# A change to a kernel

A Trainium2 kernel in raw Bass. Each change is traced through the code before it is run; then its result is given, and at the end why.

## The inputs

From the reference program:

~~~python
kernel_name = 'mk_xattn_ffn_d1_seqx_r8_d8a6bd'
~~~

The reference program's inputs, by name, type and shape:

~~~text
x: float32 [4, 512, 128]
ctx_1024: float32 [4, 154, 128]
mask_SxS2_ik0: int32 [512, 154]
L0_xattn_Wq: float32 [128, 128]
L0_xattn_bq: float32 [128]
L0_xattn_Wk: float32 [128, 128]
L0_xattn_bk: float32 [128]
L0_xattn_Wv: float32 [128, 128]
L0_xattn_bv: float32 [128]
L0_xattn_Wo: float32 [128, 128]
L0_xattn_bo: float32 [128]
L0_ffn_Wg: float32 [128, 16]
L0_ffn_W1: float32 [16, 128, 256]
L0_ffn_b1: float32 [16, 256]
L0_ffn_W11: float32 [16, 128, 256]
L0_ffn_b11: float32 [16, 256]
L0_ffn_W2: float32 [16, 256, 128]
L0_ffn_b2: float32 [16, 128]
L0_ffn_Ws1: float32 [128, 512]
L0_ffn_bs1: float32 [512]
L0_ffn_Ws11: float32 [128, 512]
L0_ffn_bs11: float32 [512]
L0_ffn_Ws2: float32 [512, 128]
L0_ffn_bs2: float32 [128]
~~~

## The kernel

This version passes the check below. Parts that the changes do not touch are left out, as marked.

~~~python
from contextlib import ExitStack
import concourse.bass as bass
from concourse import mybir
ALU = mybir.AluOpType
ACT = mybir.ActivationFunctionType
AX = mybir.AxisListType
F32 = mybir.dt.float32
F32R = mybir.dt.float32r
BF16 = mybir.dt.bfloat16
I32 = mybir.dt.int32
U32 = mybir.dt.uint32
P = 128
B, S, D = 4, 512, 128
# ... lines 14 to 18 left out
NE, H = 16, 256
NX = 18
NT = B * S // P
QT = S // P
TOK = B * S
# ... lines 24 to 26 left out
TILES = 2 * TOK // P + NE
SLOTS = TILES * P
RUN = TILES - 1
SETTLED = NE + 2 * (TOK - S) // P
PIECES = tuple((QT * c, QT) for c in range(B - 1)) + ((NT - QT, QT // 2), (NT - QT // 2, QT // 2))
GROUPS = (0, 4, 5, 1, 6, 7, 2, 8, 9, 3, 10, 11)
FILL = 8
XW = D + 2
# ... lines 35 to 53 left out
V_END = 16
CW = SKP + P
WE = 2 * H + 2 * D
WB = 2 * H + 4
WU = WB + D
RP = 5
RW = 8
# ... lines 61 to 66 stand in the diff
    def then(self, ins):
        self.k += 1
        ins.then_inc(self.sem, 1)
        self.eng.wait_ge(self.sem, self.i * self.per + (self.base + self.k))
    def enter(self, i, per, first):
        self.base, self.i, self.per, self.k = self.base + self.k - first * per, i, per, 0
    def leave(self, end):
        assert self.k == self.per, (self.k, self.per)
        self.base, self.i, self.per, self.k = self.base + end * self.per, 0, 0, 0
def reach(eng, sem, i, per, k):
    if isinstance(i, int) and i * per + k <= 0:
        return
    eng.wait_ge(sem, i * per + k)
# ... lines 80 to 85 left out
def build(nc, x, ctx_t, wq, wk, wv, wo, mask_q, mask_k, bias_cols, bv_rows, bo_rows, bs_rows, wg,
          w_shared, w_up, w_down, consts, out):
    stack = ExitStack()
    with stack:
# ... lines 90 to 93 left out
        slot_dram = nc.dram_tensor("slot_rows", (SLOTS, XW), F32, kind="Internal").ap()
        result_dram = nc.dram_tensor("result_rows", (SLOTS + 2 * TOK, D), F32, kind="Internal").ap()
# ... lines 96 to 98 left out
        xs = sb("xs", [P, NT, D])
        x_hi, x_lo = sb("x_hi", [P, TOK], F32R), sb("x_lo", [P, TOK], F32R)
# ... lines 101 to 115 left out
        on_t = sb("on_t", [P, S])
# ... lines 117 to 119 left out
        bsr = sb("bsr", [P, D])
        wg_s, wg_hl = sb("wg_s", [P, NE]), sb("wg_hl", [P, 2 * NE], F32R)
        w_raw = sb("w_raw", [P, 2, WE])
        up_b, one_b = sb("up_b", [P, P], BF16), sb("one_b", [P, P], BF16)
        w = sb("w", [P, 2, 2, 2 * H], F32R)
        wd = sb("wd", [P, NE, 2 * D])
        wr = sb("wr", [P, NE, WU])
        y_b = sb("y_b", [P, 2, D])
# ... lines 128 to 130 left out
        bor = sa("bor", [P, D])
        wo_s, bvr, ctx_s = sa("wo_s", [P, D]), sa("bvr", [P, D]), sa("ctx_s", [P, B, CW])
        identb = sa("identb", [P, P], BF16)
        mq_b, mk_b = sa("mq_b", [P, QT, SKM], BF16), sa("mk_b", [P, S], BF16)
        wq_hi, wq_lo = sa("wq_hi", [P, NG * P], F32R), sa("wq_lo", [P, NG * P], F32R)
        wk_hi, wk_lo = sa("wk_hi", [P, NG * P], F32R), sa("wk_lo", [P, NG * P], F32R)
        wv_hi, wv_lo = sa("wv_hi", [P, D], F32R), sa("wv_lo", [P, D], F32R)
# ... lines 138 to 144 left out
        v_all = sa("v_all", [P, 2, D])
        q_part, qs = sa("q_part", [P, 2, S], F32R), sa("qs", [P, NG, S], F32R)
# ... lines 147 to 149 left out
        wq_raw, wk_raw, wv_raw = ss("wq_raw", [P, NG * P]), ss("wk_raw", [P, NG * P]), ss("wv_raw", [P, D])
        mq_raw, mk_raw = ss("mq_raw", [P, QT, SK], I32), ss("mk_raw", [P, S], I32)
        setup.close()
        pf = sa("pf", [P, RP, S])
        o_s = sa("o_s", [P, S])
        rinv = sa("rinv", [P, QT, HG])
        on = sa("on", [P, QT, D])
# ... lines 157 to 162 left out
        e_s, e_h = sb("e_s", [P, 2, H]), sb("e_h", [P, RH, H])
        yo = sb("yo", [P, RO, D])
        xo = sb("xo", [P, NT, 2, D])
        f_s, f_h = sb("f_s", [P, 2, S]), sb("f_h", [P, RF, S])
        ps = stack.enter_context(nc.psum_tensor("ps", [P, 8, 512], F32))
        Q_, M_, KS_, ST_, O_, T_ = 0, 1, 2, 4, 6, 7
        AB_, SUM_ = 2, (0, 6)
        def key_bank(b, m):
            return M_ if b == 0 and m == 0 else Q_
        TX_, A_, B_, Y_ = 0, 2, 4, 6
        (ld_x, ld_c, ld_w, ld_m, ld_ctx, ld_b, zeroed, dve_step, cleared, scanned, consts_done, whi_done, ln_var, ln_std, ln_step, normed, turned_mm, turned_hi, turned_lo, lgt_mm,
         xn_done, xt_done, xhi_done, xlo_done, ctx_hi_done, ctx_split, k_mm,
         k_part_done, k_stack_done, ks_done, ksl_done, v_mm, v_done, rinv_done, vx_done, vl_done, q_mm,
         q_part_done, qs_done, smax_mm, max_done, mt_mm, qmax_done, st_mm, exp_done, pv_mm, os_done, ot_mm,
         on_done, ont_mm, ont_done, x1_mm, x1_done, w_split, lg_done, ex_in, ex_done, copied, sel_done,
         rank_mm, rank_read, slots_done, sent, tile_known, te_summed, te_mm, a_mm, b_mm, silu_done, h_done, w2_mm,
         x2_done, tx_mm, xgt_done, meta_done, gate_mm, lin_mm, esilu_done, eh_done,
         ey_mm, yo_done, out_done, stored, ld_wk, ld_wq, ld_xr, ld_cr, ld_wr, pool_cleared, bias_done, wlo_done, scaled, routing_set, wk_split, biased, w_kept, y_summed, ld_d, ln_eps, half_set, kl_picked, bo_added, q_half, qs_half, mpad_done, q_first) = (sem(n) for n in (
            "ld_x ld_c ld_w ld_m ld_ctx ld_b zeroed dve_step cleared scanned "
            "consts_done whi_done ln_var ln_std ln_step normed turned_mm turned_hi turned_lo lgt_mm "
# ... lines 183 to 185 left out
            "w_split lg_done ex_in ex_done copied sel_done rank_mm rank_read slots_done sent tile_known te_summed te_mm a_mm b_mm "
            "silu_done h_done w2_mm x2_done tx_mm xgt_done meta_done "
            "gate_mm lin_mm esilu_done eh_done ey_mm yo_done out_done stored ld_wk ld_wq ld_xr ld_cr ld_wr pool_cleared bias_done wlo_done scaled routing_set wk_split biased w_kept y_summed ld_d ln_eps half_set kl_picked bo_added q_half qs_half mpad_done q_first").split())
# ... lines 189 to 191 left out
        ld_r = [sem(f"ld_r{i}") for i in range(len(PIECES))]
# ... lines 193 to 199 left out
        def _(sp):
            sp.dma_start(xs[:, 0:QT, :], x[:, 0:QT, :]).then_inc(ld_x, 16)
# ... lines 202 to 210 left out
            sp.dma_start(xs[:, QT:NT, :], x[:, QT:NT, :]).then_inc(ld_xr, 16)
# ... lines 212 to 214 left out
            for e in range(2):
                sp.dma_start(w_raw[:, e, :], w_shared[e, :, :]).then_inc(ld_f[e], 16)
# ... lines 217 to 222 left out
            rows = slot_dram.rearrange("(g j p) n -> g p j n", p=P, j=4)
            def load_rows(g):
# ... lines 225 to 227 left out
                sp.dma_start(xg[:, g % 2, :, :], rows[GROUPS[g]]).then_inc(ld_g[g % 2], 16)
            ring = [n for n in range(RUN) if block_of(n) >= NE]
            def load_weights(d):
                n = block_of(ring[d])
                e = sp.value_load(te[0:1, n:n + 1], min_val=0, max_val=NE - 1)
                if d >= RW:
                    sp.wait_ge(yo_done, ring[d - RW] + 1)
# ... lines 235 to 249 left out
            for n in range(RUN):
# ... lines 251 to 256 left out
            def load_results(i):
                t, count = PIECES[i]
                sp.dma_start(xo[:, t:t + count, :, :], pairs[:, t:t + count, :, :]).then_inc(ld_r[i], 16)
# ... lines 260 to 263 left out
            for r in range(RO):
                sp.wait_ge(returned[r], (RUN - r + RO - 1) // RO * 16)
            for i in range(B - 1, len(PIECES)):
                load_results(i)
            for i, (t, count) in enumerate(PIECES):
                sp.wait_ge(out_done, i + 1)
                sp.dma_start(out[:, t:t + count, :], xs[:, t:t + count, :]).then_inc(stored, 16)
            sp.wait_ge(zeroed, 16)
            sp.wait_ge(stored, 16 * len(PIECES))
        @block.vector
        def _(dve):
            chain = Chain(dve, dve_step)
            link = chain.then
            def statistics(tiles, rows):
                for t, row in zip(tiles, rows):
                    last = dve.bn_stats(bn[:, t, :], row)
                return last
            def block_statistics(c):
                tiles = range(QT * c, QT * c + QT)
                link(statistics(tiles, (xs[:, t, :] for t in tiles)))
# ... lines 284 to 286 left out
            def scales(cols):
                dve.wait_ge(ln_std, 2)
                dve.scalar_tensor_tensor(out=nmr[:, cols], in0=mv[:, cols, 0], scalar=-1.0, in1=rstd[:, cols],
                                         op0=ALU.mult, op1=ALU.mult).then_inc(scaled, 1)
            def norm_block(c):
                dve.wait_ge(ln_std, 1)
                for t in range(QT):
                    last = dve.tensor_scalar(xn_b[:, t, :], xs[:, t, :], mv[:, t, 0:1], rstd[:, t:t + 1],
# ... lines 295 to 298 left out
            def batch_statistics(b, nb):
                reach(dve, x1_done, b, 1, nb + 1)
                statistics(range(QT), (batch_rows(b, nb, q) for q in range(QT))).then_inc(ln_step, 1)
                reach(dve, ln_step, b, 1, nb + 1)
                for q in range(QT):
                    last = dve.bn_aggr(mv[:, q, :], bn[:, q, :])
                last.then_inc(ln_var, 1)
            def batch_norm(b, nb):
                reach(dve, ln_std, b, 1, nb + 3)
                reach(dve, turned_lo, b, 1, nb)
                reach(dve, copied, b, 1, nb)
                for q in range(QT):
                    last = dve.tensor_scalar(xn_b[:, q, :], batch_rows(b, nb, q), mv[:, q, 0:1], rstd[:, q:q + 1],
                                             ALU.subtract, ALU.mult)
                last.then_inc(normed, 1)
            def batch_low(b, nb):
                reach(dve, turned_hi, b, 1, nb + 1)
                tok = bass.ds((b + nb) * S, S)
                dve.tensor_tensor(x_lo[:, tok], ps[:, T_, :], x_hi[:, tok].bitcast(F32), ALU.subtract).then_inc(turned_lo, 1)
# ... lines 318 to 321 left out
            def read_logits(b):
# ... lines 323 to 326 left out
                dve.tensor_tensor(lg[:, tiles, :], parts[:, :, 1, :], lg[:, tiles, :], ALU.add).then_inc(lg_done, 1)
            def pick(b, step):
                tiles = range(QT * b, QT * b + QT)
                cols = slice(QT * b, QT * b + QT)
# ... lines 331 to 346 left out
                else:
                    dve.tensor_tensor(sel[:, cols, :], one1[:, cols, :], one2[:, cols, :], ALU.add).then_inc(sel_done, 1)
                    dve.tensor_tensor(m2[:, cols].unsqueeze(2), top[:, :, 1:2], top[:, :, 0:1], ALU.subtract).then_inc(ex_in, 1)
            def gates(b):
                dve.wait_ge(ex_done, b + 1)
                tiles = slice(QT * b, QT * b + QT)
                for k, side in enumerate((-0.5, 0.5)):
                    dve.tensor_scalar(xr[k][:, tiles, D:D + 1], four(ex, b).unsqueeze(2), side, 0.5, ALU.mult, ALU.add)
            def per_row(v):
                return v.unsqueeze(1).to_broadcast([P, QT, NE])
            def slots(b, step):
                tiles = slice(QT * b, QT * b + QT)
                if step == 0:
                    dve.wait_ge(routing_set, 6)
                    dve.wait_ge(rank_mm, b + 1)
                    link(dve.tensor_tensor(cum[:, b + 1, :], ps[:, M_, QT * NE:QT * NE + NE], cum[:, b, :], ALU.add))
                    dve.tensor_tensor(rank[:, :, :], ps[:, M_, 0:QT * NE].rearrange("p (t e) -> p t e", e=NE),
                                      per_row(cum[:, b, :]), ALU.add).then_inc(rank_read, 1)
                elif step == 1:
                    link(dve.tensor_scalar(full_up[:, :], cum[:, b + 1, :], 1.0, float(P - 1), ALU.max, ALU.add))
                    link(dve.tensor_scalar(full_up[:, :], full_up[:, :], 7, None, ALU.logical_shift_right))
                    link(dve.tensor_copy(nb[:, b + 1, :], full_up[:, :]))
                elif step == 2:
                    link(dve.tensor_tensor(delta[:, b, :], nb[:, b + 1, :], nb[:, b, :], ALU.subtract))
                    dve.tensor_tensor_scan(end[:, b, :], delta[:, b, :], zero[:, 0:NE],
                                           end[:, b - 1, NE - 1:NE] if b else float(NE), ALU.add, ALU.add).then_inc(scanned, 1)
                    dve.wait_ge(rank_read, b + 1)
                    link(dve.tensor_tensor(piece[:, :, :], rank[:, :, :], per_row(thr[:, b, :]), ALU.is_ge))
                    dve.wait_ge(scanned, b + 1)
                    link(dve.tensor_tensor(q_new[:, b, :], end[:, b, :], nb[:, b + 1, :], ALU.subtract))
                elif step == 3:
                    link(dve.tensor_tensor(q_jump[:, b, :], q_new[:, b, :], q_last[:, b, :], ALU.subtract))
                    link(dve.tensor_tensor(piece[:, :, :], piece[:, :, :], per_row(q_jump[:, b, :]), ALU.mult))
                    link(dve.tensor_tensor(piece[:, :, :], piece[:, :, :], per_row(q_last[:, b, :]), ALU.add))
                    link(dve.scalar_tensor_tensor(out=rank[:, :, :], in0=piece[:, :, :], scalar=float(P),
                                                  in1=rank[:, :, :], op0=ALU.mult, op1=ALU.add))
                else:
                    for k, one in enumerate((one1, one2)):
                        link(dve.tensor_tensor(scr2[:, tiles, :], one[:, tiles, :], rank[:, :, :], ALU.mult))
                        link(dve.tensor_reduce(slot_f[:, k, tiles], scr2[:, tiles, :], AX.X, ALU.add))
                    dve.tensor_copy(slot[:, :, tiles], slot_f[:, :, tiles]).then_inc(slots_done, 1)
            def next_blocks(b):
                dve.tensor_scalar(thr[:, b + 1, :], nb[:, b + 1, :], float(P), None, ALU.mult)
                link(dve.scalar_tensor_tensor(out=q_step[:, :], in0=delta[:, b, :], scalar=0.0, in1=q_jump[:, b, :],
                                              op0=ALU.is_gt, op1=ALU.mult))
                link(dve.tensor_tensor(q_last[:, b + 1, :], q_last[:, b, :], q_step[:, :], ALU.add))
            def tile_experts():
                link(dve.tensor_scalar(past[:, :, :], end[:, :, :], cst[:, C_ROW:C_ROW + 1], None, ALU.is_le))
                link(dve.tensor_reduce(te_part[:, :], past[:, :, :], AX.X, ALU.add))
                link(dve.scalar_tensor_tensor(out=te_one[:, 0:B], in0=past[:, :, NE - 1], scalar=-float(NE), in1=te_part[:, :],
                                              op0=ALU.mult, op1=ALU.add))
                dve.tensor_reduce(te_col[:, :], te_one[:, :], AX.X, ALU.add).then_inc(te_summed, 1)
            def low_block(c):
                dve.wait_ge(xhi_done, c + 1)
                dve.tensor_tensor(x_lo[:, c * S:(c + 1) * S], ps[:, T_, :],
                                  x_hi[:, c * S:(c + 1) * S].bitcast(F32), ALU.subtract).then_inc(xlo_done, 1)
# ... lines 403 to 410 left out
            def low_weights(count, hi, lo, raw):
                dve.wait_ge(whi_done, count)
# ... lines 413 to 437 left out
            def key_stack(b, m):
# ... lines 439 to 441 left out
                dve.scalar_tensor_tensor(out=k_stack[:, m % 2, :], in0=ps[:, key_bank(b, m), 0:SKP],
                                         scalar=vec[:, V_BK + m % 4:V_BK + m % 4 + 1], in1=k_part[:, m % 2, :].bitcast(F32),
                                         op0=ALU.add, op1=ALU.subtract).then_inc(k_stack_done, 1)
            def q_stack(b, m):
                reach(dve, q_part_done, b, 4, m + 1)
                reach(dve, st_mm, b, 20, 5 * m + 5 - 20)
                dve.scalar_tensor_tensor(out=qs[:, m % 4, :], in0=ps[:, Q_, :],
                                         scalar=vec[:, V_BQ + m % 4:V_BQ + m % 4 + 1], in1=q_part[:, m % 2, :].bitcast(F32),
                                         op0=ALU.add, op1=ALU.subtract).then_inc(qs_done, 1)
            def first_queries():
                for i in range(2):
                    cols = slice(S // 2 * i, S // 2 * i + S // 2)
# ... lines 454 to 457 left out
                    last = dve.scalar_tensor_tensor(out=qs[:, 0, cols], in0=ps[:, (Q_, O_)[i], cols], scalar=vec[:, V_BQ:V_BQ + 1],
                                                    in1=q_part[:, 0, cols].bitcast(F32), op0=ALU.add, op1=ALU.subtract)
                    last.then_inc((qs_half, qs_done)[i], 1)
            def row_max(b, m, step):
                a = step % 2
                for i in range(2):
                    reach(dve, smax_mm, b, 32, 8 * m + 2 * step + i + 1)
                    dve.tensor_reduce(mpad[:, m % 2, step // 2 * 2 + i, 96 + 2 * a:98 + 2 * a],
# ... lines 466 to 477 left out
            def value_rows(b, nb):
# ... lines 479 to 481 left out
                dve.tensor_tensor(v_all[:, :, :], ps[:, M_, 0:2 * D].rearrange("p (a n) -> p a n", a=2),
                                  bvr[:, :].unsqueeze(1).to_broadcast([P, 2, D]), ALU.add).then_inc(v_done, 1)
            def add_attention(b, nb):
# ... lines 485 to 488 left out
                dve.tensor_tensor(xs[:, tiles, :], ps[:, T_, :].rearrange("p (q d) -> p q d", q=QT), xs[:, tiles, :],
                                  ALU.add).then_inc(x1_done, 1)
            def batch(b):
                last = b == B - 1
                for g in range(NG):
# ... lines 494 to 496 left out
                    if b == 0 and g == 1:
                        scales(slice(QT, NT))
# ... lines 499 to 506 left out
                    if g == 0 and b >= 2:
                        slots(b - 2, 0)
# ... lines 509 to 516 left out
                    if g == 0 and b >= 2:
                        slots(b - 2, 1)
                    if g == 1 and b:
                        add_attention(b, -1)
                        batch_statistics(b, -1)
                    if g == 2 and b:
                        batch_low(b, -1)
                    if next2:
                        q_stack(b, g + 2)
                    if g == 3 and last:
                        for step in range(1, 4):
                            pick(b - 1, step)
# ... lines 529 to 536 left out
                    if g == 0 and b >= 2:
                        slots(b - 2, 2)
                        slots(b - 2, 3)
                    if g == 2 and b >= 2:
                        gates(b - 2)
                        slots(b - 2, 4)
                        next_blocks(b - 2)
                    if next2:
                        row_max(b, g + 2, 0)
                    if g == 1 and b:
                        batch_norm(b, -1)
# ... lines 548 to 564 left out
            def linear_half(k):
                u = k % 4
                dve.wait_ge(b_mm, k + 1)
                dve.wait_ge(silu_done, k + 1)
                if k >= RF:
                    dve.wait_ge(w2_mm, QT * ((k - RF) // 4) + QT)
                dve.scalar_tensor_tensor(out=f_h[:, k % RF, :], in0=ps[:, AB_ + 2 * (k % 2) + 1, :],
                                         scalar=vec[:, V_B11 + u:V_B11 + u + 1], in1=f_s[:, k % 2, :],
                                         op0=ALU.add, op1=ALU.mult).then_inc(h_done, 1)
            def add_shared(c):
                dve.wait_ge(w2_mm, QT * c + QT)
                rows = xs[:, QT * c:QT * c + QT, :]
                dve.tensor_tensor(rows, ps[:, SUM_[c % 2], :].rearrange("p (q d) -> p q d", q=QT), rows,
                                  ALU.add).then_inc(x2_done, 1)
            def publish_tiles():
                dve.wait_ge(te_mm, 1)
# ... lines 581 to 624 stand in the diff
                dve.tensor_copy(gate[:, cols].unsqueeze(2), xg[:, g % 2, :, D:D + 1])
                dve.tensor_tensor(dest[:, cols].unsqueeze(2), xg[:, g % 2, :, D + 1:D + 2],
                                  cst[:, C_SPARE + 4 * g:C_SPARE + 4 * g + 4].unsqueeze(2),
                                  ALU.max).then_inc(meta_done, 1)
            def hidden(n):
                dve.wait_ge(lin_mm, n + 1)
                if n >= RH:
                    dve.wait_ge(ey_mm, n - RH + 1)
                for c in range(2):
                    dve.wait_ge(esilu_done, 2 * n + c + 1)
                    cols = slice(P * c, P * c + P)
                    dve.scalar_tensor_tensor(out=e_h[:, n % RH, cols], in0=ps[:, B_ + n % 2, cols],
                                             scalar=up_weights(n)[:, 2 * H + 2 + c:2 * H + 3 + c], in1=e_s[:, n % 2, cols],
                                             op0=ALU.add, op1=ALU.mult).then_inc(eh_done, 1)
            def result(n):
# ... lines 640 to 643 left out
                dve.tensor_tensor(y_b[:, n % 2, :], ps[:, Y_ + n % 2, 0:D], up_weights(n)[:, WB:WB + D],
                                  ALU.add).then_inc(y_summed, 1)
                dve.wait_ge(y_summed, n + 1)
                dve.tensor_scalar(yo[:, n % RO, :], y_b[:, n % 2, :], gate[:, n:n + 1], None,
                                  ALU.mult).then_inc(yo_done, 1)
            meta(0)
            for n in range(RUN + 2):
                if n < RUN:
                    hidden(n)
                if n >= 2:
# ... lines 654 to 664 stand in the diff
                reach(pool, k_stack_done, b, 4, m + 1)
                reach(pool, st_mm, b, 20, 5 * m + 5 - 20)
                for j in range(HG):
                    pool.tensor_scalar(ks[:, HG * (m % 4) + j, :], k_stack[:, m % 2, :],
                                       cst[:, C_SELM + j:C_SELM + j + 1],
                                       cst[:, C_SELO + j:C_SELO + j + 1], ALU.mult, ALU.add).then_inc(ks_done, 1)
                reach(pool, ksl_done, b, 4, m)
# ... lines 672 to 675 left out
                pool.tensor_tensor(ksl[:, m % 4, :, :], kl_part[:, :, :],
                                   cst[:, C_LAST:C_LAST + HG * 32].rearrange("p (j i) -> p j i", j=HG),
                                   ALU.add).then_inc(ksl_done, 1)
# ... lines 679 to 681 left out
            def values(b, m):
                reach(pool, v_done, b, 1, m // 4 + 1)
                reach(pool, pv_mm, b, 20, 5 * m + 5 - 20)
                cols = slice(32 * (m % 4), 32 * (m % 4) + 32)
                pool.tensor_copy(vx[:, HG * (m % 4):HG * (m % 4) + HG, 0:DK],
                                 v_all[:, 0, cols].rearrange("p (h d) -> p h d", d=DK)).then_inc(vx_done, 1)
                pool.tensor_tensor(vl[:, m % 4, :, 0:DK],
                                   v_all[:, 1, cols].rearrange("p (j d) -> p j d", d=DK),
                                   cst[:, C_QUAD:C_QUAD + HG].unsqueeze(2).to_broadcast([P, HG, DK]),
                                   ALU.mult).then_inc(vl_done, 1)
            def split_weights(e):
                pool.wait_ge(ld_f[e], 16)
                pool.tensor_copy(w[:, e, 0, :], w_raw[:, e, 0:2 * H]).then_inc(w_split, 1)
                pool.wait_ge(w_split, 2 * e + 1)
                pool.tensor_tensor(w[:, e, 1, :], w_raw[:, e, 0:2 * H], w[:, e, 0, :].bitcast(F32), ALU.subtract).then_inc(w_split, 1)
            def inverse_std(count, cols):
                pool.tensor_scalar(var[:, cols], mv[:, cols, 1], EPS, None, ALU.add).then_inc(ln_eps, 1)
                pool.wait_ge(ln_eps, count)
                pool.tensor_tensor(rstd[:, cols], var[:, cols], half[:, cols], ALU.pow).then_inc(ln_std, 1)
            def batch_inverse_std(b, nb):
                reach(pool, ln_var, b, 1, nb + 3)
                inverse_std(b + nb + 3, slice(0, QT))
# ... lines 704 to 712 left out
            def routing_constants():
# ... lines 714 to 717 left out
                for k in range(2):
                    pool.tensor_copy(xr[k][:, :, D + 1:D + 2],
                                     cst[:, C_DEST + NT * k:C_DEST + NT * k + NT].unsqueeze(2)).then_inc(routing_set, 1)
            def batch(b):
                last = b == B - 1
                for g in range(NG):
                    if b == 0 and g == 3:
                        pool.wait_ge(ld_wr, 32)
                        pool.wait_ge(xn_done, B)
                        pool.dma_start(xs[:, :, :], bor[:, :].unsqueeze(1).to_broadcast([P, NT, D]),
                                       accum_op=ALU.add).then_inc(bo_added, 16)
                    if b == 1 and g == 1:
                        pool.wait_ge(ld_b, 16)
                        pool.wait_ge(ld_d, 32)
                        pool.dma_start(wr[:, :, WB:WB + D], bsr[:, :].unsqueeze(1).to_broadcast([P, NE, D]),
                                       accum_op=ALU.add).then_inc(biased, 16)
# ... lines 734 to 743 left out
                    if b == 0 and g == 0:
                        pool.wait_ge(ln_var, 2)
                        inverse_std(2, slice(QT, NT))
# ... lines 747 to 758 left out
            inverse_std(1, slice(0, QT))
# ... lines 760 to 774 left out
            for n in range(RUN):
                pool.wait_ge(yo_done, n + 1)
# ... lines 777 to 780 left out
        def _(act):
            def batch_high(b, nb):
                reach(act, turned_mm, b, 1, nb + 1)
                act.activation(x_hi[:, bass.ds((b + nb) * S, S)], ps[:, T_, :], ACT.Copy).then_inc(turned_hi, 1)
# ... lines 785 to 791 left out
            def norm_rows(c):
                act.wait_ge(scaled, 1)
                act.wait_ge(xt_done, c)
                for q in range(QT):
                    t = QT * c + q
                    last = act.activation(xn_b[:, q, :], xs[:, t, :], ACT.Identity, bias=nmr[:, t:t + 1],
                                          scale=rstd[:, t:t + 1])
                last.then_inc(xn_done, 1)
            def high_block(c):
                act.wait_ge(xt_done, c + 1)
                act.activation(x_hi[:, c * S:(c + 1) * S], ps[:, T_, :], ACT.Copy).then_inc(xhi_done, 1)
# ... lines 803 to 840 left out
            def batch(b):
                last = b == B - 1
                for g in range(NG):
# ... lines 844 to 864 left out
                    if g == 2 and b:
                        batch_high(b, -1)
# ... lines 867 to 877 left out
            def first_queries():
                for i in range(2):
                    act.wait_ge((q_first, q_mm)[i], 1)
                    cols = slice(S // 2 * i, S // 2 * i + S // 2)
                    act.activation(q_part[:, 0, cols], ps[:, (Q_, O_)[i], cols], ACT.Identity, bias=mbq[:, 0:1],
# ... lines 883 to 902 left out
            def silu(k):
                u = k % 4
                act.wait_ge(a_mm, k + 1)
                reach(act, h_done, 0, 0, k - 1)
                act.activation(f_s[:, k % 2, :], ps[:, AB_ + 2 * (k % 2), :], ACT.Silu,
                               bias=vec[:, V_B1 + u:V_B1 + u + 1]).then_inc(silu_done, 1)
            outputs(B - 1, NG - 1)
            silu(0)
            turned_outputs(B - 1, 0)
# ... lines 912 to 925 stand in the diff
                if g >= 2:
                    act.wait_ge(lin_mm, 4 * (g - 1))
                act.activation(x_t[:, g % 2, :], ps[:, TX_ + g % 2, :], ACT.Copy).then_inc(xgt_done, 1)
            def silu_tile(n):
                act.wait_ge(gate_mm, n + 1)
                for c in range(2):
                    if n >= 2:
                        act.wait_ge(eh_done, 2 * (n - 2) + c + 1)
                    cols = slice(P * c, P * c + P)
                    act.activation(e_s[:, n % 2, cols], ps[:, A_ + n % 2, cols], ACT.Silu,
                                   bias=up_weights(n)[:, 2 * H + c:2 * H + c + 1]).then_inc(esilu_done, 1)
            x_group(0)
            for n in range(RUN):
# ... lines 939 to 944 stand in the diff
                pe.matmul(out_ap, w_hi_ap, m_hi_ap, start=start, stop=False)
                pe.matmul(out_ap, w_hi_ap, m_lo_ap, start=False, stop=False)
                return pe.matmul(out_ap, w_lo_ap, m_hi_ap, start=False, stop=stop)
            def turn_block(c):
                pe.wait_ge(xn_done, c + 1)
                if c >= 2:
# ... lines 951 to 954 left out
            def keep_clock(count):
                for i in range(count):
# ... lines 957 to 960 left out
            def keys(b, m):
                reach(pe, ctx_split, b, 1, m // 4 + 1)
                reach(pe, qs_done, b, 4, m)
                w = slice(P * (m % 4), P * (m % 4) + P)
                split_mm(ps[:, key_bank(b, m), 0:SKP], wk_hi[:, w], wk_lo[:, w], c_hi[:, 0:SKP], c_lo[:, 0:SKP]).then_inc(k_mm, 1)
            def queries(b, m):
# ... lines 967 to 969 left out
                tok = bass.ds(b * S + m // 4 * S, S)
                w = slice(P * (m % 4), P * (m % 4) + P)
                split_mm(ps[:, Q_, :], wq_hi[:, w], wq_lo[:, w], x_hi[:, tok], x_lo[:, tok]).then_inc(q_mm, 1)
            def values(b, nb):
                reach(pe, qmax_done, b, 4, 4 * nb)
                reach(pe, lg_done, b, 1, nb - 1)
                for a, w in enumerate((slice(0, P), slice(SKP, SKP + P))):
                    last = split_mm(ps[:, M_, D * a:D * a + D], c_hi[:, w], c_lo[:, w], wv_hi[:, :], wv_lo[:, :])
                last.then_inc(v_mm, 1)
            def score_rows(b, m, step):
                a = step % 2
                if b or m or step >= 2:
# ... lines 982 to 984 left out
                for i in range(2):
                    q = step // 2 * 2 + i
                    reach(pe, max_done, b, 32, 8 * m + 2 * step + i - 1)
                    o = ps[:, KS_ + i, 0:2 * SKM].rearrange("p (c k) -> p c k", c=2)
                    if a == 0:
                        pe.matmul(o, identb[:, :], mq_b[:, q:q + 1, :].to_broadcast([P, 2, SKM]), start=True, stop=False,
                                  skip_group_check=True)
                    pe.matmul(o, qs[0:96, m % 4, P * q:P * q + P], ks[0:96, h:h + 2, 0:SKM],
                              start=False, stop=True, skip_group_check=True).then_inc(smax_mm, 1)
# ... lines 994 to 1004 left out
            def scores(b, m, t):
# ... lines 1006 to 1012 left out
                else:
                    if t <= 2:
                        pe.matmul(o, identb[:, :], mk_b[:, :], start=True, stop=False, skip_group_check=True)
                    lhs = ks[:, HG * g + t - 1, 0:P]
                pe.matmul(o, lhs, qs[:, g, :], start=t == 0, stop=True, skip_group_check=True).then_inc(st_mm, 1)
            def weighted(b, m, t):
                n, g = 5 * m + t, m % 4
                reach(pe, exp_done, b, 20, 5 * m + (1, 5, 5, 5, 5)[t])
                if t == 0:
# ... lines 1022 to 1024 left out
                    last = pe.matmul(ps[:, O_, :], vl[:, g, :, :], pf[:, n % RP, :], start=True, stop=False,
                                     skip_group_check=True)
                else:
                    j = t - 1
                    last = pe.matmul(ps[32 * j:32 * j + 32, O_, :], vx[:, HG * g + j, :], pf[:, n % RP, :],
                                     start=False, stop=True, skip_group_check=True)
# ... lines 1031 to 1043 left out
            def turn_normed(b, nb):
                reach(pe, normed, b, 1, nb + 1)
                if nb:
                    reach(pe, on_done, b, 4, 1)
                for q in range(QT):
                    last = pe.transpose(ps[:, T_, P * q:P * q + P], xn_b[:, q, :], ident)
                last.then_inc(turned_mm, 1)
            def logits(b, nb):
                reach(pe, turned_lo, b, 1, nb + 1)
                reach(pe, qmax_done, b, 4, 4)
                reach(pe, rank_read, b, 1, nb)
                for q in range(QT):
                    tok = bass.ds((b + nb) * S + P * q, P)
                    o = ps[:, M_, 2 * NE * q:2 * NE * q + 2 * NE]
                    pe.matmul(o, x_hi[:, tok], wg_hl[:, :], start=True, stop=False, skip_group_check=True)
                    last = pe.matmul(o[:, 0:NE], x_lo[:, tok], wg_hl[:, 0:NE], start=False, stop=True,
                                     skip_group_check=True)
                last.then_inc(lgt_mm, 1)
            def rank_rows(b):
                pe.wait_ge(routing_set, 6)
                pe.wait_ge(sel_done, b + 1)
                picks = sel[:, QT * b:QT * b + QT, :]
                for t in range(QT):
                    pe.matmul(ps[:, M_, QT * NE:QT * NE + NE], one_b[:, :], picks[:, t, :], start=t == 0,
                              stop=t == QT - 1, skip_group_check=True)
                pe.matmul(ps[:, M_, 0:QT * NE], up_b[:, :], picks.rearrange("p t e -> p (t e)"), start=True, stop=True,
                          skip_group_check=True)
                for t in range(QT - 1):
                    n = QT - 1 - t
                    last = pe.matmul(ps[:, M_, NE * (t + 1):QT * NE].rearrange("p (a e) -> p a e", e=NE), one_b[:, :],
                                     picks[:, t:t + 1, :].to_broadcast([P, n, NE]), start=False, stop=True,
                                     skip_group_check=True)
                last.then_inc(rank_mm, 1)
# ... lines 1077 to 1087 left out
            def batch(b):
                last = b == B - 1
                for g in range(NG):
# ... lines 1091 to 1096 left out
                    if g == 0 and b >= 2:
                        rank_rows(b - 2)
# ... lines 1099 to 1111 left out
                    if g == 2 and b:
                        turn_normed(b, -1)
# ... lines 1114 to 1121 left out
                    if last and g == 3:
                        rank_rows(b - 1)
# ... lines 1124 to 1132 left out
                    if g == 2 and b:
                        logits(b, -1)
            def first_queries():
                pe.wait_ge(xhi_done, 1)
                pe.wait_ge(wk_split, 2)
                w = slice(0, P)
                halves = ((Q_, slice(0, S // 2)), (O_, slice(S // 2, S)))
                for bank, cols in halves:
                    pe.matmul(ps[:, bank, cols], wq_hi[:, w], x_hi[:, cols], start=True, stop=False)
                    pe.matmul(ps[:, bank, cols], wq_lo[:, w], x_hi[:, cols], start=False, stop=False)
                pe.wait_ge(xlo_done, 1)
                for (bank, cols), done in zip(halves, (q_first, q_mm)):
                    pe.matmul(ps[:, bank, cols], wq_hi[:, w], x_lo[:, cols], start=False, stop=True).then_inc(done, 1)
# ... lines 1146 to 1159 left out
            score_rows(0, 0, 3)
            pe.wait_ge(mpad_done, 2)
            turn_max(0, 0)
            keep_clock(2)
            scores(0, 0, 0)
            pe.wait_ge(consts_done, 2)
            scores(0, 0, 1)
# ... lines 1167 to 1180 stand in the diff
                for q in tiles:
                    for u in range(4):
                        last = pe.matmul(ps[:, SUM_[c % 2], P * q:P * q + P],
                                         f_h[:, (4 * c + u) % RF, P * q:P * q + P],
                                         w_raw[:, u // 2, 2 * H + P * (u % 2):2 * H + P * (u % 2) + P],
                                         start=u == 0, stop=u == 3)
                    last.then_inc(w2_mm, 1)
            def tile_row():
                pe.wait_ge(te_summed, 1)
# ... lines 1190 to 1225 stand in the diff
            def turn_rows(g):
                pe.wait_ge(ld_g[g % 2], 16 + 16 * (g // 2))
                if g >= 2:
                    pe.wait_ge(xgt_done, g - 1)
                for j in range(4):
                    last = pe.transpose(ps[:, TX_ + g % 2, P * j:P * j + P], xg[:, g % 2, j, 0:D], ident)
                last.then_inc(tx_mm, 1)
            def up(n):
# ... lines 1234 to 1238 left out
                rows = x_t[:, g % 2, P * (n % 4):P * (n % 4) + P]
                if n >= 2:
                    pe.wait_ge(esilu_done, 2 * (n - 1))
                for c in range(2):
                    last = pe.matmul(ps[:, A_ + n % 2, P * c:P * c + P], weights[:, P * c:P * c + P], rows,
                                     start=True, stop=True)
                last.then_inc(gate_mm, 1)
                if n >= 2:
                    pe.wait_ge(eh_done, 2 * (n - 1))
                for c in range(2):
                    last = pe.matmul(ps[:, B_ + n % 2, P * c:P * c + P], weights[:, H + P * c:H + P * c + P], rows,
                                     start=True, stop=True)
                last.then_inc(lin_mm, 1)
            def down(n, e):
                pe.wait_ge(eh_done, 2 * n + 2)
                if n >= 2:
                    pe.wait_ge(yo_done, n - 1)
                o = ps[:, Y_ + n % 2, 0:D]
                for c in range(2):
                    last = pe.matmul(o, e_h[:, n % RH, P * c:P * c + P],
                                     wd[:, bass.ds(e, 1), D * c:D * c + D].rearrange("p a n -> p (a n)"),
                                     start=c == 0, stop=c == 1)
# ... lines 1261 to 1267 stand in the diff
            for n in range(RUN + 2):
                if n % 4 == 1 and n // 4 + 1 < TILES // 4:
                    turn_rows(n // 4 + 1)
                if n < RUN:
# ... lines 1272 to 1281 stand in the diff
    p = np.arange(P)
    c[:, C_ID:C_ID + P] = np.eye(P)
    c[:, C_MQ] = p // 32 == 1
    c[:, C_MK] = p // 32 == 2
    for j in range(HG):
        c[:, C_HEAD + j] = (p < 96) & ((p % 32) // DK == j)
        before = j - 2 if j >= 2 else -1
# ... lines 1289 to 1308 left out
def kernel(x, ctx_1024, mask_SxS2_ik0, L0_xattn_Wq, L0_xattn_bq, L0_xattn_Wk, L0_xattn_bk, L0_xattn_Wv, L0_xattn_bv,
# ... lines 1310 to 1314 left out
    def stacked(w):
        return np.tile(np.asarray(w).T.reshape(D, NG, 1, 32), (1, 1, 4, 1)).reshape(D, NG * P)
    def stacked_bias(v):
        return np.tile(np.asarray(v).reshape(NG, 1, 32), (1, 4, 1)).reshape(NG, P).T
    def halves(w):
        return np.stack([w[..., 0:H], w[..., H:2 * H]])
    ctx_t = np.zeros((D, B, CW), np.float32)
# ... lines 1322 to 1327 left out
    def chunks(w):
        return np.asarray(w).reshape(-1, 2, P, D).transpose(0, 2, 1, 3).reshape(-1, P, 2 * D)
    b1, b11 = (halves(v).reshape(4, P).T for v in (L0_ffn_bs1, L0_ffn_bs11))
    biases = np.concatenate([np.asarray(v).reshape(NE, 2, P) for v in (L0_ffn_b1, L0_ffn_b11)], axis=1).transpose(0, 2, 1)
    b2 = np.tile(np.asarray(L0_ffn_b2).reshape(NE, 1, D), (1, P, 1))
    arrays = {
        "x": np.asarray(x).reshape(NT, P, D).transpose(1, 0, 2),
# ... lines 1335 to 1355 left out
    out = nc.dram_tensor("out", (P, NT, D), F32, kind="ExternalOutput").ap()
    build(nc, *aps, out)
    r = run_bass_kernel_spmd(nc, [arrays], core_ids=[0])
    return r.results[0]["out"].transpose(1, 0, 2).reshape(B, S, D)
~~~

## The check

Each version is built for the chip and then run in the instruction-level simulator with its race detector on. The run must end, and the outputs must be finite and agree with the reference within bounds. A version can fail by a data race, a semaphore race, a deadlock, NaN or inf, wrong values, a read of memory that it has not written, or a refusal by the build. The simulator fills memory that was never written with NaN and refuses most reads of bytes that still belong to an earlier tile. The race detector takes semaphore waits and drains, with what follows from them, as order. Queue order serves between TensorE's matmuls and transposes, except in the row-tile case below; on another engine it does not order a compute instruction's write after an earlier compute instruction's read, whatever the distance. It also counts as data races, when nothing orders them, two engines on one PSUM bank and 32-partition quadrant, reads included; two matmuls from different row tiles of one tiling mode into one bank and quadrant; and two Pool instructions in which different Q7 cores both read or both write the same 16 partitions, the cores being counted from each operand's start partition. A wait on an engine's compute instruction covers its earlier compute instructions. Most reads of SBUF or PSUM bytes last written under another tensor's name are refused, padding included.

## Change 1, to the kernel above

~~~diff
--- before.py
+++ after.py
@@ -61,6 +61,7 @@
 RH = 3
 RF = 8
 RO = 8
+EARLY = 4 * (B - 1)
 class Chain:
     def __init__(self, eng, sem):
         self.eng, self.sem, self.base, self.i, self.per, self.k = eng, sem, 0, 0, 0, 0
@@ -581,44 +582,37 @@
                 dve.tensor_copy(te[:, :], ps[0:1, M_, 0:TILES]).then_inc(tile_known, 1)
             last = B - 1
             gates(last - 1)
-            slots(last - 1, 0)
+            for step in range(3):
+                slots(last - 1, step)
             normalize(last, NG - 1)
-            slots(last - 1, 1)
+            for step in range(3, 5):
+                slots(last - 1, step)
             linear_half(0)
-            slots(last - 1, 2)
-            slots(last - 1, 3)
             add_attention(last, 0)
+            batch_statistics(last, 0)
             linear_half(1)
-            batch_statistics(last, 0)
             linear_half(2)
+            batch_norm(last, 0)
+            next_blocks(last - 1)
             linear_half(3)
-            batch_norm(last, 0)
-            slots(last - 1, 4)
+            batch_low(last, 0)
             linear_half(4)
-            batch_low(last, 0)
-            next_blocks(last - 1)
-            linear_half(5)
             read_logits(last)
             for step in range(4):
                 pick(last, step)
+            gates(last)
+            for step in range(5):
+                slots(last, step)
+            linear_half(5)
+            tile_experts()
             linear_half(6)
-            gates(last)
-            for step in range(3):
-                slots(last, step)
             linear_half(7)
-            for step in range(3, 5):
-                slots(last, step)
-            linear_half(8)
-            tile_experts()
-            linear_half(9)
+            publish_tiles()
             add_shared(0)
-            publish_tiles()
-            for k in range(10, 16):
+            for k in range(8, EARLY):
                 linear_half(k)
-                if k == 13:
-                    add_shared(1)
+            add_shared(1)
             add_shared(2)
-            add_shared(3)
             def meta(g):
                 dve.wait_ge(ld_g[g % 2], 16 * (g // 2) + 16)
                 cols = slice(4 * g, 4 * g + 4)
@@ -654,11 +648,24 @@
                     result(n - 2)
                 if n % 4 == 2 and n // 4 + 1 < TILES // 4:
                     meta(n // 4 + 1)
-            for i, (t, count) in enumerate(PIECES):
+            def add_results(i):
+                t, count = PIECES[i]
                 dve.wait_ge(ld_r[i], 16)
                 rows = xs[:, t:t + count, :]
                 link(dve.tensor_tensor(rows, rows, xo[:, t:t + count, 0, :], ALU.add))
-                dve.tensor_tensor(rows, rows, xo[:, t:t + count, 1, :], ALU.add).then_inc(out_done, 1)
+                return dve.tensor_tensor(rows, rows, xo[:, t:t + count, 1, :], ALU.add)
+            for c in range(B - 1):
+                linear_half(EARLY + c)
+                add_results(c).then_inc(out_done, 1)
+            linear_half(EARLY + B - 1)
+            for i in range(B - 1, len(PIECES)):
+                link(add_results(i))
+                t, count = PIECES[i]
+                q = t % QT
+                dve.wait_ge(w2_mm, QT * (B - 1) + q + count)
+                dve.tensor_tensor(xs[:, t:t + count, :], xs[:, t:t + count, :],
+                                  ps[:, SUM_[(B - 1) % 2], P * q:P * (q + count)].rearrange("p (q d) -> p q d", d=D),
+                                  ALU.add).then_inc(out_done, 1)
         @block.gpsimd
         def _(pool):
             def key_stacks(b, m):
@@ -912,14 +919,11 @@
             silu(1)
             silu(2)
             silu(3)
+            batch_high(B - 1, 0)
             silu(4)
-            batch_high(B - 1, 0)
-            silu(5)
             copy_rows(B - 1, 0)
-            silu(6)
             gate_exp(B - 1)
-            silu(7)
-            for k in range(8, 16):
+            for k in range(5, EARLY):
                 silu(k)
             def x_group(g):
                 act.wait_ge(tx_mm, g + 1)
@@ -939,6 +943,8 @@
                 silu_tile(n)
                 if n % 4 == 1 and n // 4 + 1 < TILES // 4:
                     x_group(n // 4 + 1)
+            for k in range(EARLY, 4 * B):
+                silu(k)
         @block.tensor
         def _(pe):
             def split_mm(out_ap, w_hi_ap, w_lo_ap, m_hi_ap, m_lo_ap, start=True, stop=True):
@@ -1167,14 +1173,18 @@
             score_rows(0, 1, 0)
             for b in range(B):
                 batch(b)
+            def first_half(k, m):
+                if m == 0:
+                    reach(pe, silu_done, 0, 0, k - 1)
+                else:
+                    reach(pe, h_done, 0, 0, k - 1)
+                e, u, tok = k % 4 // 2, k % 2, slice(k // 4 * S, k // 4 * S + S)
+                cols = slice(H * m + P * u, H * m + P * u + P)
+                split_mm(ps[:, AB_ + 2 * (k % 2) + m, :], w[:, e, 0, cols], w[:, e, 1, cols], x_hi[:, tok],
+                         x_lo[:, tok]).then_inc((a_mm, b_mm)[m], 1)
             def first(k):
-                reach(pe, silu_done, 0, 0, k - 1)
-                reach(pe, h_done, 0, 0, k - 1)
-                e, u, tok = k % 4 // 2, k % 2, slice(k // 4 * S, k // 4 * S + S)
-                for m, done in ((0, a_mm), (1, b_mm)):
-                    cols = slice(H * m + P * u, H * m + P * u + P)
-                    split_mm(ps[:, AB_ + 2 * (k % 2) + m, :], w[:, e, 0, cols], w[:, e, 1, cols], x_hi[:, tok],
-                             x_lo[:, tok]).then_inc(done, 1)
+                for m in range(2):
+                    first_half(k, m)
             def second(c, tiles):
                 pe.wait_ge(h_done, 4 * c + 4)
                 reach(pe, x2_done, 0, 0, c - 1)
@@ -1190,36 +1200,44 @@
                 pe.matmul(ps[:, M_, 0:TILES], te_col[:, :].to_broadcast([P, P]), ident[:, 0:TILES], start=True,
                           stop=True).then_inc(te_mm, 1)
             pe.wait_ge(w_split, 4)
-            first(0)
+            first_half(0, 0)
             turn_out(B - 1, NG - 1)
-            first(1)
+            first_half(0, 1)
             turn_batch(B - 1, 0)
+            first_half(1, 0)
             project(B - 1, 0)
+            first_half(1, 1)
             first(2)
             first(3)
+            turn_normed(B - 1, 0)
             first(4)
-            first(5)
-            turn_normed(B - 1, 0)
+            logits(B - 1, 0)
+            first_half(5, 0)
             second(0, (0, 1))
-            logits(B - 1, 0)
+            rank_rows(B - 1)
+            first_half(5, 1)
+            second(0, (2, 3))
             first(6)
-            second(0, (2,))
-            rank_rows(B - 1)
             first(7)
+            tile_row()
             first(8)
-            second(0, (3,))
+            second(1, (0, 1))
             first(9)
-            second(1, (0, 1))
             second(1, (2, 3))
             first(10)
-            tile_row()
             first(11)
-            first(12)
-            second(2, (0, 1))
-            for k in range(13, 16):
-                first(k)
-            second(2, (2, 3))
-            second(3, (0, 1))
+            second(2, (0, 1, 2, 3))
+            def last_second():
+                c = B - 1
+                for u in range(4):
+                    pe.wait_ge(h_done, 4 * c + u + 1)
+                    for q in range(QT):
+                        last = pe.matmul(ps[:, SUM_[c % 2], P * q:P * q + P],
+                                         f_h[:, (4 * c + u) % RF, P * q:P * q + P],
+                                         w_raw[:, u // 2, 2 * H + P * (u % 2):2 * H + P * (u % 2) + P],
+                                         start=u == 0, stop=u == 3, skip_group_check=True)
+                        if u == 3:
+                            last.then_inc(w2_mm, 1)
             def expert_of(n):
                 i = block_of(n)
                 return pe.value_load(te[0:1, i:i + 1], min_val=0, max_val=NE - 1) if i >= NE else i
@@ -1261,7 +1279,6 @@
                 last.then_inc(ey_mm, 1)
             pe.wait_ge(x2_done, B - 1)
             turn_rows(0)
-            second(3, (2, 3))
             pe.wait_ge(tile_known, 1)
             pe.wait_ge(ld_d, 32)
             experts = {0: expert_of(0)}
@@ -1272,10 +1289,16 @@
                     up(n)
                 if 1 <= n < RUN:
                     experts[n] = expert_of(n)
-                if n == 2:
-                    pe.wait_ge(x2_done, B)
                 if n >= 2:
                     down(n - 2, experts.pop(n - 2))
+            pe.wait_ge(esilu_done, 2 * RUN)
+            first_half(EARLY, 0)
+            pe.wait_ge(eh_done, 2 * RUN)
+            first_half(EARLY, 1)
+            for k in range(EARLY + 1, 4 * B):
+                first(k)
+            pe.wait_ge(yo_done, RUN)
+            last_second()
 def constants():
     import numpy as np
     c = np.zeros((P, C_END), np.float32)
~~~

### Trace

1. Hunks in order.
 - `EARLY = 4 * (B - 1)`, which is 12.
 - DVE middle: `slots`, `batch_statistics`, `batch_norm`, `batch_low`, `pick`, `gates`, `tile_experts` and `publish_tiles` are reordered around `linear_half`; the loop stops at k=11 and `add_shared(3)` goes.
 - DVE tail: `add_results`, `linear_half(12..15)`, and a final add that reads PSUM bank `SUM_[1]`, bank 6.
 - ACT: `batch_high` moves before `silu(4)`; `silu(12..15)` moves after the tile loop.
 - PE: `first` is split into `first_half`; calls are reordered; `last_second` is new (bank 6, `w2_mm`); `second(3, ..)` and the `x2_done, B` wait go; the tail adds waits on `esilu_done`, `eh_done` and `yo_done`.

2. Does `first_half` drop a needed wait? Half m=0 writes bank 2+2*(k%2), last read by `silu(k-2)`; it waits for `silu_done` k-1, which counts silu 0..k-2. Half m=1 writes the next bank, last read by `linear_half(k-2)`; it waits for `h_done` k-1. For k=2 both counts are 1; for k=11 both are 10. Each bank keeps its own reader's wait.

3. Can the reordered middle deadlock?
 - PE issues `first_half(0,0)`, `turn_out`, `first_half(0,1)`, `turn_batch`, `first_half(1,0)`, `project`. DVE does `normalize` before `linear_half(0)`, and `turn_out` does not wait on anything behind it. ACT has `silu(0)` before `turned_outputs` and `a_mm` 1 precedes `turn_out`.
 - `turn_normed(3,0)` follows `first(3)`, which needs `h_done` 2; DVE gives that by `linear_half(1)`, then `linear_half(2)` and `batch_norm`. ACT runs `silu(3)`, `batch_high`, `silu(4)`. DVE's `batch_low` follows `linear_half(3)`, fed by `first(3)`.
 - `logits` follows `first(4)`, whose `h_done` 3 comes before `batch_low`. `rank_rows(3)` waits for `sel_done` 4, given by `pick`, before which DVE has done `linear_half(4)`; the preceding `second(0,(0,1))` needs `h_done` 4, already given.
 - `tile_experts` precedes `linear_half(6)`, so `tile_row` after `first(7)` has its `te_summed`; `publish_tiles` follows. `first(8)` needs `h_done` 7, and `linear_half(7)` precedes `publish_tiles`.
 No cycle appears in printed lines; the bodies of `project`, `turn_out` and `copy_rows` are left out.

4. Middle counts. `linear_half(8..11)` waits for `w2_mm` 4, given by `second(0)`. `second(2)` waits for `h_done` 12 and `x2_done` 1; `add_shared(0)` supplies the latter before k=8. `add_shared(1)` and `add_shared(2)` need 8 and 12. `turn_rows(0)` waits for `x2_done` 3, covering DVE's reads of banks 0 and 6 before the tile loop reuses them.

5. Tail reuse of banks. Experts use A in banks 2, 3, B in 4, 5, Y in 6, 7. `first_half(12,0)` writes bank 2 and `first_half(12,1)` bank 3 after `esilu_done` 94 (RUN=47), so `silu_tile` reads have ended. `first(13)` writes banks 4 and 5 after `eh_done` 94, which closes the `hidden` reads. `last_second` writes bank 6 after `yo_done` 47, beyond the last `result`. Slots of `f_h`: k=12..15 use 4..7, last read by `second(1)`, and the DVE waits for `w2_mm` 8.

6. Does the tail stall? `linear_half(12)`, then `add_results(0)` waits for `ld_r[0]`; the SP load that serves it needs only returned tiles as far as printed. `first(14)` needs `h_done` 13, which `linear_half(12)` supplies. `last_second` takes u by u on `h_done` 13..16. Its u=3 increments bring `w2_mm` from 12 to 13, 14, 15, 16. Nothing printed blocks.

7. `xs` rows of chunk 3: formerly `add_shared(3)` wrote them; now `add_attention` is the last writer, and its `x1_done` is awaited in `batch_statistics`. The two result adds and the shared add are chained by `link`. `out_done` rises once per piece, five times, matching SP's `i + 1`.

8. Do the final reads of bank 6 respect PE's writes? PIECES 3 and 4 are (12,2) and (14,2). For i=3, q=0 and count=2, so `dve.wait_ge(w2_mm, QT * (B - 1) + q + count)` waits for 14. That count arrives when u=3 has finished q=0 and q=1. PE goes straight on: for q=2 and q=3 the matmuls write `ps[:, SUM_[c % 2], P * q:P * q + P]`, bank 6, all 128 partitions, with no wait between. DVE meanwhile reads `ps[:, 6, 0:256]`, all partitions. Columns differ, but the bank and all four quadrants are the same. The Trainium skill's PSUM page says a collision goes by bank × quadrant, even for disjoint columns.

9. Does anything else order them? The DVE lines before the read wait on `ld_r[3]`, the chain and `h_done`-side inputs of `linear_half(15)`: none follows PE's u=3, q=2 and q=3 matmuls. PE has no later wait on `out_done`. So q=2, q=3 writes and the piece-3 read are unordered: a bank race. Piece 4 waits for 16 and is clean.

10. Accumulation in `last_second`: u is outer, q inner, `start=u == 0` for every q. u=0, q=0 clears bank 6's bits and sets columns 0..127; q=1 clears the whole bank again, and so on. After u=0, only columns 384..511 have bits set. At u=1 with start False, q=0..2 find clear bits and overwrite, losing u=0's product. The skill's PSUM page describes precisely this lost partial sum, with no error raised; `skip_group_check=True` silences a group check. `second` had q outer, so each group ended before the next start. Tiles 12, 13 and 14 therefore lose one of four shared-FFN chunks: finite but wrong.

11. Weighing: two faults in the new tail. The values fault is certain, but shows only when outputs are compared after the run. The bank race has no ordering on any schedule, since order is judged by semaphores, and is reported during the run. The forecast is a data race on PSUM bank 6 between PE's q=2, q=3 matmuls and DVE's piece-3 add, with wrong values behind it.

Verdict before the run: it fails with a data race (chance of passing: 2 in 100).

### Result

The version failed with a data race.

~~~text
PsumBankConflict: PSUM bank conflict (core 0): DVE READ(ps) and the earlier PE WRITE(ps) both use PSUM bank 6, partitions 0-31, and nothing orders them: the earlier instruction is PE instruction #1282 and engine DVE is only synchronized with PE instructions through #1280.
Prior Instruction I-6485 :  PE Matmult out=[dt.float32@ps_set+3456:[[4096, 128], [1, 128]]] in=[dt.float32@w_raw_set+1408:[[1536, 128], [1, 128]], dt.float32@f_h_set+3968:[[4096, 128], [1, 128]]] start_tensor_calc=False stop_tensor_calc=True tile_size=(128, 128) tile_position=(0, 0)  update:S[w2_mm]++1
Current Instruction I-2147 : DVE TensorTensor wait:S[w2_mm]>=14 out=[dt.float32@xs_set+1536:[[2048, 128], [1, 256]]] in=[dt.float32@xs_set+1536:[[2048, 128], [1, 256]], dt.float32@ps_set+3072:[[4096, 128], [1, 256]]] op=AluOpType.add  update:S[out_done]++1
~~~

## Trying a fix

Steps 8 and 9 found this: I-2147 waits for w2_mm 14, reached by PE #1280, while PE #1282 (offset 3456, q=3) writes bank 6 unordered. Step 10's lost sums share the cause, one bank for four open tiles; one bank per tile cures both.

~~~diff
--- before.py
+++ after.py
@@ -663,7 +663,8 @@
                 t, count = PIECES[i]
                 q = t % QT
+                bank = (Y_, TX_)[q // 2]
                 dve.wait_ge(w2_mm, QT * (B - 1) + q + count)
                 dve.tensor_tensor(xs[:, t:t + count, :], xs[:, t:t + count, :],
-                                  ps[:, SUM_[(B - 1) % 2], P * q:P * (q + count)].rearrange("p (q d) -> p q d", d=D),
+                                  ps[:, bank:bank + count, 0:D],
                                   ALU.add).then_inc(out_done, 1)
         @block.gpsimd
@@ -1233,8 +1234,8 @@
                     pe.wait_ge(h_done, 4 * c + u + 1)
                     for q in range(QT):
-                        last = pe.matmul(ps[:, SUM_[c % 2], P * q:P * q + P],
+                        last = pe.matmul(ps[:, (Y_, TX_)[q // 2] + q % 2, 0:P],
                                          f_h[:, (4 * c + u) % RF, P * q:P * q + P],
                                          w_raw[:, u // 2, 2 * H + P * (u % 2):2 * H + P * (u % 2) + P],
-                                         start=u == 0, stop=u == 3, skip_group_check=True)
+                                         start=u == 0, stop=u == 3)
                         if u == 3:
                             last.then_inc(w2_mm, 1)
~~~

Tiles q=0..3 get banks 6, 7, 0 and 1, so each start clears only its own sum, and count 14 closes banks 6 and 7 before the first read. The esilu_done wait for 94 covers the last x_group reads of banks 0 and 1; yo_done 47 covers 6 and 7. The new risks are a two-bank DVE read, the group check now active, and a fault the race hid. None is visible in the printed counts. Chance of passing: 88 in 100.

The patched version passed the check.

The run confirms that the build and the simulator accept one bank per tile, with the reads spanning two banks and the group check active; the patched version was not run on a chip. The patch cures the fault. It adds no wait: the DVE still starts piece 3 at count 14, so that overlap and the order of `u` outside `q` stay. It gives up only spare banks. No run tested the race and the lost sums apart, so the accumulation part is not proven separately.

## Why change 1 failed

Two engines may not use one PSUM bank and quadrant without order between them, even on disjoint columns; the check and the Trainium skill's PSUM page both say so. Before the change, `add_shared` waited for `QT * c + QT`, all four increments of a chunk, so no matmul of that chunk was left, and the next chunk in that bank waited in `second` for its `x2_done`. On a chip the skill page describes an unarbitrated collision, with wrong reads where the accesses coincide.

The trace in hindsight. The forecast of the trace was right. Step 8 decided it, and step 9 found no other order; both hold. Recounted: RUN = 47, `esilu_done` 94, `f_h` slots 4 to 7, `w2_mm` 13 to 16, five pieces.

Step 10's second fault follows from the code and the zero-region rule, but no run showed it alone; the patched version lacks it, since each group has its own bank. Step 3 rested on left-out bodies, as it says, and step 6 on the left-out call of `load_results` for the first pieces; the patched version, which keeps those lines, shows no deadlock there.

To carry over. When a change lets a reader take part of a PSUM result early, check whether the remaining matmuls still write the same bank and quadrant with nothing to order them against the read, and whether interleaved groups there each use `start`.
